# A change to a kernel

A Trainium2 kernel in raw Bass. Each change is traced through the code before it is run; then its result is given, and at the end why.

## The inputs

From the reference program:

~~~python
kernel_name = 'mk_adaln_ffn_d2_seqx_r2_0e5e32'
~~~

The reference program's inputs, by name, type and shape:

~~~text
x: float32 [32, 128, 1024]
itok_B_1_198: int32 [32]
itok_B_0_6: int32 [32]
L0_cond_weights: float32 [200, 128, 128]
L0_ffn_gate_w: float32 [64, 1024]
L0_ffn_wg: float32 [64, 1024, 384]
L0_ffn_wu: float32 [64, 1024, 384]
L0_ffn_wd: float32 [64, 384, 1024]
L1_cond_W: float32 [1024, 1024]
L1_cond_A: float32 [8, 16, 1024]
L1_cond_Bm: float32 [8, 1024, 16]
L1_cond_scalings: float32 [8]
L1_ffn_base_w: float32 [1024, 1024]
L1_ffn_base_b: float32 [1024]
L1_ffn_router_w: float32 [8, 1024]
L1_ffn_router_b: float32 [8]
L1_ffn_lora_A: float32 [8, 1024, 16]
L1_ffn_lora_B: float32 [8, 16, 1024]
~~~

## The kernel

This version passes the check below. Parts that the changes do not touch are left out, as marked.

~~~python
from contextlib import ExitStack
import concourse.bass as bass
from concourse import mybir
F32 = mybir.dt.float32
F32R = mybir.dt.float32r
BF16 = mybir.dt.bfloat16
I32 = mybir.dt.int32
ALU = mybir.AluOpType
ACT = mybir.ActivationFunctionType
AX_X = mybir.AxisListType.X
P = 128
NB = 32
D = 1024
E = 64
I = 384
CAP = 256
TOK = NB * P
NA = 8
R = 16
NX = D + NA + NA * R
# ... lines 21 to 24 left out
UN = 1536
NRAW = 4
# ... lines 27 to 36 stand in the diff
    def mark(self, ins):
        self.n += 1
        ins.then_inc(self.sem, 1)
        return self.n
    def link(self, ins):
        self.eng.wait_ge(self.sem, self.mark(ins))
def adaln_ffn_kernel(nc, x, cond, adap, w0, gate_w, wg, wu, wd, W, A, Bm, scal,
# ... lines 44 to 47 left out
    yd = nc.dram_tensor("yd", (TOK + P, D), F32, kind="Internal").ap()
    yd4 = yd.rearrange("t (f s) -> (t f) s", f=4)
    wdr = nc.dram_tensor("wdr", (TOK + P, E), F32, kind="Internal").ap()
    acc = nc.dram_tensor("accd", (TOK + P, D), F32, kind="Internal").ap()
# ... lines 52 to 55 left out
    with ExitStack() as ctx:
        def sb(name, shape, dt, stack=None):
            return (stack or ctx).enter_context(nc.sbuf_tensor(name, shape, dt))
        def sem(name):
            return ctx.enter_context(nc.semaphore(name))
        ps = ctx.enter_context(nc.psum_tensor("ps", [P, 8, 512], F32))
        def bank(b, a=0, z=512, p=P):
            return ps[0:p, b, a:z]
        ident = sb("ident", [P, P], F32)
# ... lines 65 to 67 left out
        slot = sb("slot", [P, 2], F32)
        dum = sb("dum", [P, 1], F32)
        pf = sb("pf", [P, 1], F32)
        t128 = sb("t128", [P, 2, E], F32)
        rowi = sb("rowi", [P, 2 * E], I32)
        toki = sb("toki", [P, 2 * E], I32)
# ... lines 74 to 77 left out
        f4 = sb("f4", [P, 2], F32)
# ... lines 79 to 81 left out
        raw = sb("raw", [P, NRAW, UN], F32, moe)
# ... lines 83 to 90 left out
        tokf = sb("tokf", [P, 4, 2], F32, moe)
# ... lines 92 to 94 left out
        sil = sb("sil", [P, CAP], F32, moe)
        prod = sb("prod", [P, CAP], F32, moe)
        G = sb("G", [P, 2, 2, P], F32, moe)
        Gj = sb("Gj", [P, 2, P], F32, moe)
        cnt = sb("cnt", [P, 2], F32, moe)
# ... lines 100 to 127 left out
        top8 = sb("m8", [P, 4, 8], F32, rt)
# ... lines 129 to 134 left out
        c0s = sb("c0s", [NB2, P + 2], BF16, rt)
        oh1 = sb("oh1", [NB2, CAP], BF16, rt)
        oh = sb("oh", [NB2, CAP], BF16, rt)
# ... lines 138 to 151 left out
        Xg = sb("Xg", [P, 2, 4, 256], F32, moe)
        XR = sb("XR", [P, 2, 4, 8, 32], F32, moe)
        XX = sb("XX", [P, 2, 8, 2 * CAP], F32R, moe)
# ... lines 155 to 165 left out
        BL = sb("BL", [P, 8, NX], F32R, pre)
        pre.close()
        def xin(i):
            n = i // 4
            if i % 4 < NS or n == NB // 4 - 1:
                return xt[:, i % 4, :]
            if n < 5:
                return xkA[:, n, :] if n < 2 else xkB[:, n - 2, :]
            return (xkC if n == 5 else xkD)[:, 0, :]
# ... lines 175 to 180 left out
        m8 = sb("m8a", [P, 2, NX], F32R)
# ... lines 182 to 185 left out
        xas = sb("xas", [P, P], F32)
# ... lines 187 to 190 left out
        z2 = sb("z2", [P, 14], F32)
# ... lines 192 to 211 left out
        def abank(f):
            return 3 + 4 * f
# ... lines 214 to 219 stand in the diff
        d_ts = [sem(f"d_ts{i}") for i in range(4)]
        d_wy = sem("d_wy")
        s_c0, s_oh, s_g0, s_rc = sem("s_c0"), sem("s_oh"), sem("s_g0"), sem("s_rc")
# ... lines 223 to 231 left out
        s_cte, s_cb, s_idx = sem("s_cte"), sem("s_cb"), sem("s_idx")
        d_raw = [sem(f"d_raw{i}") for i in range(NRAW)]
        s_H, s_L, s_up, s_dn = sem("s_H"), sem("s_L"), sem("s_up"), sem("s_dn")
        s_tq, s_f, s_c2, s_gs = sem("s_tq"), sem("s_f"), sem("s_c2"), sem("s_gs")
        s_hh, s_hl = sem("s_hh"), sem("s_hl")
        s_x0, s_h0 = sem("s_x0"), sem("s_h0")
        s_sl, s_hp, s_out, s_tok, s_wc = sem("s_sl"), sem("s_hp"), sem("s_out"), sem("s_tok"), sem("s_wc")
        d_g = [sem(f"d_g{i}") for i in range(2)]
        d_xg = [sem(f"d_xg{i}") for i in range(2)]
        d_wg = [sem(f"d_wg{i}") for i in range(2)]
        s_vt, s_vh, s_vl, s_i4, s_gwp = sem("s_vt"), sem("s_vh"), sem("s_vl"), sem("s_i4"), sem("s_gwp")
# ... lines 243 to 253 left out
        s_xh, s_xl = sem("s_xh"), sem("s_xl")
        s_xa, s_xat, s_xah, s_xal = sem("s_xa"), sem("s_xat"), sem("s_xah"), sem("s_xal")
# ... lines 256 to 264 stand in the diff
                pos[(k, e)] = len(units)
                units.append((k, e))
        for e in range(E):
            stream(["gA", "uA", "gB", "uB", "dA", "dB"] if e >= 2 else ["gA", "gB", "uA", "uB", "dA", "dB"], e)
        def unit_src(n):
            k, e = units[n]
            h = 0 if k[1] == "A" else 1
            if k[0] == "d":
                return wd[e].rearrange("(j p) h -> p j h", p=P)[:, :, h * 512:(h + 1) * 512]
            v = (wg if k[0] == "g" else wu)[e].rearrange("(p k) i -> p k i", k=8)
            return v[:, 4 * h:4 * h + 4, :]
# ... lines 276 to 281 stand in the diff
                eng.wait_ge(s_dn, 4 * (e + 1))
# ... lines 283 to 288 stand in the diff
            return 0 if j < 3 else 1 if j < 5 else 2
        def bcast(ap1, n):
# ... lines 291 to 293 left out
        def _(eng):
            def load_t(i):
                eng.dma_start(xin(i), x_r[i * P:(i + 1) * P, :]).then_inc(d_x[i % 4], 16)
# ... lines 297 to 303 left out
                eng.dma_start(scp[R * a:R * a + R, :],
                              scal[a:a + 1].rearrange("(a n) -> a n", a=1).to_broadcast([R, 1])).then_inc(d_bc, 16)
# ... lines 306 to 319 stand in the diff
                if i < NB:
                    if i >= 4:
                        eng.wait_ge(s_Y, 2 * (i - 3))
                        if i % 4 < NS:
                            eng.wait_ge(d_as[i % 4], 16 * (i // 4))
                    if i >= 3:
                        load_t(i)
                if i == NB - 1:
                    eng.wait_ge(s_zr, 1)
                    for dst in (yd, acc):
                        eng.dma_start(dst[TOK:TOK + P, :].rearrange("p (q s) -> p q s", q=4),
                                      zrow[:, :].unsqueeze(1).to_broadcast([P, 4, 256])).then_inc(d_z, 16)
                    eng.dma_start(wdr[TOK:TOK + P, :], zrow[:, 0:E]).then_inc(d_z, 16)
                    eng.dma_start(tab[E * NB:E * NB + 1, :], zrow[0:1, 0:P]).then_inc(d_z, 16)
                if i >= 1 and (i - 1) % 4 < NS:
# ... lines 335 to 357 stand in the diff
                        eng.dma_start(laR[:, :, e, :],
                                      lora_A[e].rearrange("(q p) r -> p q r", p=P)).then_inc(d_la, 16)
# ... lines 360 to 372 left out
            eng.wait_ge(s_L, len(units) - 2)
# ... lines 374 to 376 left out
            eng.wait_ge(s_L, len(units))
# ... lines 378 to 383 left out
            eng.dma_start(ar, A.rearrange("a r d -> (a r) d")).then_inc(d_ab, 16)
# ... lines 385 to 426 left out
            for t in range(4, NB + 6):
                if 6 <= t < NB + 5:
                    eng.wait_ge(s_fin, 2 * (t - 5))
                    eng.dma_start(out_r[(t - 6) * P:(t - 5) * P, :], osb[:, t % 3, :]).then_inc(d_o[t % 3], 16)
                if t < NB:
                    eng.dma_start(x1[:, t % 6, :], acc[t * P:(t + 1) * P, :]).then_inc(d_x1[t % 6], 16)
# ... lines 433 to 435 left out
            for n, g in enumerate((2, 0, 1)):
                a, z = CG[g][0], min(CG[g][1], D)
                eng.wait_ge(s_fin, 2 * t + 1 + n)
# ... lines 439 to 442 left out
        def _(eng):
            ch = Count(eng, s_pc)
# ... lines 445 to 457 left out
            for b in range(NB):
                if b >= 16:
                    eng.wait_ge(s_Y, 2 * (b - 15))
                eng.indirect_dma_start(wall[:, b % 16, :], None, w0_r,
                                       bass.IndirectOffsetOnAxis(ap=cidx[:, b:b + 1], axis=0))\
                   .then_inc(d_w[wgroup[b]], 16)
            ch.link(eng.memset(comp[:, :], 1.0))
            eng.affine_select(out=comp[:, :], in_=comp[:, :], compare_op=ALU.is_ge, fill=0.0,
                              base=-1, pattern=[[-1, P]], channel_multiplier=1)
# ... lines 467 to 498 stand in the diff
                    i = 2 * q + c
                    eng.indirect_dma_start(Xg[:, c, q, :], None, yd4,
                                           bass.IndirectOffsetOnAxis(ap=idx4[:, e % 4, i:i + 1], axis=0))\
                       .then_inc(d_xg[c], 16)
            def gather_w(e):
                if e >= 2:
                    eng.wait_ge(s_wc, e - 1)
                else:
                    eng.wait_ge(d_wy, 16 * NB // 4)
                for c in range(2):
                    eng.indirect_dma_start(Wg[:, e % 2, c, :], None, wdr,
                                           bass.IndirectOffsetOnAxis(ap=toki[:, c * E + e:c * E + e + 1], axis=0))\
                       .then_inc(d_wg[e % 2], 16)
            def scatter(e):
                if e >= 1:
                    eng.wait_ge(d_sc, 32 * e)
                else:
                    for s in range(2):
                        eng.wait_ge(d_ak[s], 16 * len(KEPT[s]))
                for c in range(2):
# ... lines 519 to 542 stand in the diff
                    gather_x(e + 2, 1)
                    gather_w(e + 2)
            eng.wait_ge(d_sc, 32 * E)
            def gather_a(t):
# ... lines 547 to 550 left out
                eng.indirect_dma_start(ats[:, t % 2, :], None, atd,
                                       bass.IndirectOffsetOnAxis(ap=aidx[:, t:t + 1], axis=0)).then_inc(d_ga[t % 2], 16)
            def gather_m(t):
                if t >= 2:
                    eng.wait_ge(s_k8, t - 1)
                eng.indirect_dma_start(m8[0:3 * R, t % 2, :].bitcast(F32), None, m8d,
                                       bass.IndirectOffsetOnAxis(ap=midx[0:3 * R, t:t + 1], axis=0))\
                   .then_inc(d_gm[t % 2], 16)
# ... lines 559 to 567 stand in the diff
            eng.wait_ge(d_bi, 32)
            def add_bias(t):
                eng.wait_ge(d_x1[t % 6], 16 * (t // 6 + 1))
                eng.tensor_tensor(x1[:, t % 6, :], x1[:, t % 6, :], bias[:, :], ALU.add).then_inc(s_pb, 1)
# ... lines 572 to 579 left out
        def _(eng):
# ... lines 581 to 637 left out
                           start=True, stop=True).then_inc(s_cum, 1)
            def direct_counts():
# ... lines 640 to 646 stand in the diff
                    mm = eng.matmul(ps[q, 1, P:P + E], macc[:, 0:NB, e], ones[:, 0:E], start=True, stop=True)
# ... lines 648 to 657 stand in the diff
                p, odd = divmod(i - 3, 2)
# ... lines 659 to 673 left out
            def keep_busy(n):
                for _ in range(n):
                    eng.matmul(bank(0, 0, P), ident[:, :], ident[:, :], start=True, stop=True)
            def turn_0():
                eng.wait_ge(s_yr, NB)
                direct_rows()
                keep_busy(8)
# ... lines 681 to 691 stand in the diff
                if e:
                    eng.wait_ge(s_vl, 2 * e + 2)
                for b in range(3):
# ... lines 695 to 697 left out
                    for g, kind in enumerate("gu"):
                        out = 2 * (n % 2) + g
                        for k in range(8):
                            u = pos[(kind + ("A" if k < 4 else "B"), e)]
                            if e == 0 and n == 0 and g == 0 and k % 4 == 0:
                                eng.wait_ge(s_vl, k // 4 + 1)
# ... lines 704 to 706 left out
                            wh, wl, xx = HR[:, s, o:o + P], LR[:, s, o:o + P], XX[:, e % 2, k, :]
                            if k == 0:
                                eng.matmul(bank(out), wh, xx, start=True, stop=False)
                                eng.matmul(bank(out, 0, CAP), wl, xx[:, 0:CAP], start=False, stop=False)
                            else:
# ... lines 712 to 718 stand in the diff
                    for o in range(4):
# ... lines 720 to 722 left out
                        s = (pos[("dA" if h == 0 else "dB", e)] + 2) % NHL
# ... lines 724 to 866 left out
        def _(eng):
# ... lines 868 to 901 left out
            def copy_c(q):
# ... lines 903 to 907 left out
                eng.activation(cb[:, q % 4, :], bank(6 + q % 2, P, 2 * P), ACT.Copy).then_inc(s_cte, 1)
# ... lines 909 to 912 left out
            def share(i):
                eng.wait_ge(s_rc, i + 1)
                eng.activation(wy[:, i, :], wm[:, i % 4, :], ACT.Copy, scale=rc[:, i % 4:i % 4 + 1]).then_inc(s_wy, 1)
# ... lines 916 to 921 left out
            eng.activation(gHL[:, :, 0:E], bank(4).rearrange("p (k e) -> p k e", k=8), ACT.Copy).then_inc(s_gh, 1)
            for i in range(NB + 8):
# ... lines 924 to 943 left out
                if 10 <= i < NB + 3 and (i - 10) % 4 == 0:
# ... lines 945 to 951 stand in the diff
                    eng.wait_ge(d_ak[1], 16 * len(KEPT[1]))
                if n >= NHL:
                    wait_retired(eng, n - NHL)
# ... lines 955 to 982 stand in the diff
                eng.wait_ge(s_up, n + 1)
                if n:
                    eng.wait_ge(s_hp, n)
                b0 = 2 * (n % 2)
                eng.activation(gu[:, :, :], ps[:, b0:b0 + 2, CAP:2 * CAP], ACT.Copy).then_inc(s_c2, 1)
            def silu(n):
                eng.wait_ge(s_gs, n + 1)
                eng.activation(sil[:, :], gu[:, 0, :], ACT.Silu).then_inc(s_sl, 1)
            def high_h(n):
                e, b = divmod(n, 3)
                eng.wait_ge(s_hp, n + 1)
                if e:
                    eng.wait_ge(s_dn, 4 * e)
                eng.activation(hH[:, b, :], prod[:, :], ACT.Copy).then_inc(s_hh, 1)
            def result(e, c, h):
                if e:
                    eng.wait_ge(d_sc, 32 * e)
                eng.wait_ge(s_wc, e + 1)
                eng.wait_ge(s_dn, 4 * e + 2 * c + h + 1)
                eng.activation(ot[:, c, h * 512:(h + 1) * 512], bank(4 + 2 * c + h), ACT.Copy,
                               scale=wcol[:, c * E + e:c * E + e + 1]).then_inc(s_out, 1)
            def high_w(j):
# ... lines 1005 to 1012 left out
                eng.activation(WH[:, j % 2, :, :], src, ACT.Copy).then_inc(s_wh, 1)
            def high_b(n):
# ... lines 1015 to 1018 left out
                else:
                    f, j = divmod(n - 1, 8)
                    eng.activation(BH[:, 4 * f:4 * f + 4, j * P:(j + 1) * P],
# ... lines 1022 to 1097 stand in the diff
                silu(3 * e + 1)
                high_h(3 * e + 1)
                if e + 1 < E:
                    split("uA", e + 1)
# ... lines 1102 to 1121 left out
            def high_m(j):
# ... lines 1123 to 1136 left out
                eng.activation(MH[:, k, 784 + R:NX + R], bank(b0 + 2, 0, NX - 784), ACT.Copy).then_inc(s_mh, 1)
            def high_t():
                for f in range(2):
                    eng.wait_ge(s_at, f + 1)
                    eng.activation(MH[:, 6, 0:D].rearrange("p (a k r) -> p k a r", a=NA, k=8)[:, 4 * f:4 * f + 4],
                                   bank(abank(f)).rearrange("p (k a r) -> p k a r", k=4, a=NA), ACT.Copy).then_inc(s_ath, 1)
# ... lines 1143 to 1185 left out
            eng.activation(lbH[:, :], lb, ACT.Copy).then_inc(s_lbh, 1)
# ... lines 1187 to 1201 left out
        def _(eng):
            ch = Count(eng, s_dv)
# ... lines 1204 to 1212 left out
            eng.tensor_scalar(cidx[:, :], condi[:, :], float(P), pf[:, 0:1], ALU.mult, ALU.add).then_inc(s_cidx, 1)
# ... lines 1214 to 1220 left out
            eng.tensor_tensor(gHL[:, :, E:2 * E], bank(4).rearrange("p (k e) -> p k e", k=8),
                              gHL[:, :, 0:E].bitcast(F32), ALU.subtract).then_inc(s_gl, 1)
            eng.wait_ge(d_bc, 16 * 9)
            eng.tensor_scalar(aidx[:, :], adi[:, :], float(P), pf[:, 0:1], ALU.mult, ALU.add)
            eng.tensor_scalar(pq[:, 0:1], pf[:, 0:1], float(R), float(P - R), ALU.is_ge, ALU.mult)
            ch.link(eng.tensor_scalar(pq[:, 1:2], pf[:, 0:1], float(2 * R), float(P - R), ALU.is_ge, ALU.mult))
# ... lines 1227 to 1233 stand in the diff
            def evac_q(i):
                if i >= NY:
                    eng.wait_ge(d_ys[i % NY], 16 * (i // NY))
                    eng.wait_ge(s_T, 2 * (i - NY) + 2)
# ... lines 1238 to 1240 left out
            def low_y(i, f):
# ... lines 1242 to 1244 left out
                eng.tensor_tensor(yTL[a], bank(2 + f).rearrange("p (k t) -> p k t", k=4), yTH[a].bitcast(F32),
                                  ALU.subtract).then_inc(s_yl, 1)
# ... lines 1247 to 1269 left out
            def weigh(i):
                b = i % 4
                eng.wait_ge(s_e, i + 1)
                if i >= 4:
                    eng.wait_ge(s_wy, i - 3)
                seen["w", i] = ch.mark(eng.scalar_tensor_tensor(
                    wm[:, b, :], zr[:, b, :], MARK, eb[:, b, :], ALU.is_ge, ALU.mult, accum_out=sm[:, b:b + 1]))
            def invert(i):
                eng.wait_ge(s_dv, seen["w", i])
                b = i % 4
                eng.reciprocal(rc[:, b:b + 1], sm[:, b:b + 1]).then_inc(s_rc, 1)
# ... lines 1281 to 1344 left out
            def direct_token(e):
                if e == 0:
                    for s in range(NY):
# ... lines 1348 to 1360 stand in the diff
                                  ALU.add).then_inc(s_tok, 2)
            def table_rows():
                eng.wait_ge(s_cb, NB // 2)
                ch.link(eng.tensor_tensor(tsum[:, :, :], tacc[:, :, 0:E], tacc[:, :, E:2 * E], ALU.add))
                eng.tensor_scalar(t128[:, :, :], tsum[:, :, :], float(P), None, ALU.mult)
                ch.link(eng.tensor_tensor(rowi[:, :].rearrange("p (c e) -> p c e", c=2), tsum[:, :, :], e32[:, :, :],
                                          ALU.add))
                eng.engine_nop().then_inc(s_idx, 1)
# ... lines 1369 to 1377 stand in the diff
                if n == 5:
                    eng.wait_ge(d_ak[0], 16 * len(KEPT[0]))
                if n == 6:
# ... lines 1381 to 1412 stand in the diff
                eng.tensor_tensor(gu[:, :, :], ps[:, b0:b0 + 2, 0:CAP], gu[:, :, :], ALU.add).then_inc(s_gs, 1)
            def product(n):
                eng.wait_ge(s_sl, n + 1)
                if n:
                    eng.wait_ge(s_hh, n)
                eng.tensor_tensor(prod[:, :], sil[:, :], gu[:, 1, :], ALU.mult).then_inc(s_hp, 1)
            def low_h(n):
                eng.wait_ge(s_hh, n + 1)
# ... lines 1421 to 1427 stand in the diff
                    seen["t", e] = ch.mark(ins)
            def token(e):
                eng.wait_ge(s_dv, seen["t", e])
                for c in range(2):
                    n = ch.mark(eng.tensor_scalar(tokf[:, e % 4, c:c + 1], t128[:, c, e:e + 1], cnt[:, c:c + 1],
                                                  dum[:, 0:1], ALU.add, ALU.min))
                eng.wait_ge(s_dv, n)
                eng.tensor_copy(toki[:, :].rearrange("p (c e) -> p c e", c=2)[:, :, e], tokf[:, e % 4, :])\
                   .then_inc(s_tok, 2)
            def column(e):
                eng.wait_ge(d_wg[e % 2], 32 * (e // 2 + 1))
                eng.tensor_copy(wcol[:, :].rearrange("p (c e) -> p c e", c=2)[:, :, e], Wg[:, e % 2, :, e])\
# ... lines 1440 to 1531 stand in the diff
                    if e + 2 < E:
                        index(e + 2)
                    low_x(e + 1, 0)
                    low_x(e + 1, 1)
# ... lines 1536 to 1553 left out
                if e == E - 1:
                    eng.wait_ge(s_up, 3 * E)
                    eng.wait_ge(s_bh, 1)
                    eng.tensor_tensor(BL[:, :, D + NA:NX], laR[:, :, :, :].rearrange("p q a r -> p q (a r)"),
                                      BH[:, :, D + NA:NX].bitcast(F32), ALU.subtract).then_inc(s_bl, 1)
# ... lines 1559 to 1563 left out
            for n in range(17):
                eng.wait_ge(s_bh, n + 2)
                if n == 0:
                    ins = eng.tensor_tensor(BL[:, :, D:D + NA], bank(0, 0, 64).rearrange("p (q a) -> p q a", q=8),
                                            BH[:, :, D:D + NA].bitcast(F32), ALU.subtract)
                else:
                    f, j = divmod(n - 1, 8)
                    a = (slice(None), slice(4 * f, 4 * f + 4), slice(j * P, (j + 1) * P))
                    ins = eng.tensor_tensor(BL[a], bank(n % 4).rearrange("p (q n) -> p q n", q=4),
                                            BH[a].bitcast(F32), ALU.subtract)
                ins.then_inc(s_bl, 1)
# ... lines 1575 to 1577 left out
            def low_m(j):
# ... lines 1579 to 1589 left out
                eng.tensor_tensor(ML[:, k, 784 + R:NX + R], bank(b0 + 2, 0, NX - 784),
                                  MH[:, k, 784 + R:NX + R].bitcast(F32), ALU.subtract).then_inc(s_ml, 1)
# ... lines 1592 to 1597 left out
            def low_t():
                for f in range(2):
                    eng.wait_ge(s_ath, f + 1)
                    a = (slice(None), slice(4 * f, 4 * f + 4))
                    eng.tensor_tensor(ML[:, 6, 0:D].rearrange("p (a k r) -> p k a r", a=NA, k=8)[a],
                                      bank(abank(f)).rearrange("p (k a r) -> p k a r", k=4, a=NA),
                                      MH[:, 6, 0:D].rearrange("p (a k r) -> p k a r", a=NA, k=8)[a].bitcast(F32),
                                      ALU.subtract).then_inc(s_atl, 1)
            def low_r(t):
# ... lines 1607 to 1609 left out
                eng.tensor_tensor(xtl(t).rearrange("p j (q t) -> p q j t", q=4), xr(t),
                                  xth(t).rearrange("p j (q t) -> p q j t", q=4).bitcast(F32),
                                  ALU.subtract).then_inc(s_xl, 1)
            eng.wait_ge(s_dn, 4 * E)
            low_w(1)
            for j in range(9):
# ... lines 1616 to 1620 left out
                low_m(j)
                if j + 2 < 9:
# ... lines 1623 to 1634 stand in the diff
                                bank(b2, o, o + R).unsqueeze(1).to_broadcast([P, 3, R])).then_inc(s_xa, 1)
            def low_a(t):
                eng.wait_ge(s_xah, t + 1)
                eng.tensor_tensor(xaS[2 * R:3 * R, :], ps[2 * R:3 * R, 6, 0:P], xaS[2 * R:3 * R, :].bitcast(F32),
                                  ALU.subtract).then_inc(s_xal, 1)
            def gate_of(t):
                b2, o = lbank(t) + 2, D - XA[0] + R * (1 - t % 2)
# ... lines 1642 to 1648 stand in the diff
                    eng.wait_ge(s_e2, t)
                ch.link(eng.tensor_scalar(z2[:, 0:NA], lg2[:, :], mx2[:, 0:1], ZMIN, ALU.subtract, ALU.max))
                eng.engine_nop().then_inc(s_z2, 1)
                ch.link(eng.max(t8[:, :], z2[:, :]))
# ... lines 1653 to 1660 left out
                eng.tensor_tensor(mg[:, :].rearrange("p (a r) -> p a r", a=NA),
                                  bank(b2, o + NA, o + NA + P).rearrange("p (a r) -> p a r", a=NA),
                                  gate[:, :].unsqueeze(2).to_broadcast([P, NA, R]), ALU.mult).then_inc(s_mg, 1)
# ... lines 1664 to 1667 left out
            def final(t):
                b0, s, o = lbank(t), t % 6, R * (1 - t % 2)
                eng.wait_ge(s_lo, t + 1)
                eng.wait_ge(s_pb, t + 1)
                if t >= 3:
                    eng.wait_ge(d_o[t % 3], 16 * (t // 3))
                eng.tensor_tensor(osb[:, t % 3, 0:784].rearrange("p (g n) -> p g n", g=2), ps[:, b0:b0 + 2, 0:392],
                                  x1[:, s, 0:784].rearrange("p (g n) -> p g n", g=2), ALU.add).then_inc(s_fin, 1)
                eng.tensor_tensor(osb[:, t % 3, 784:D], bank(b0 + 2, o, o + D - 784), x1[:, s, 784:D],
                                  ALU.add).then_inc(s_fin, 1)
            def final_last():
                t = NB - 1
                b0, s, o = lbank(t), t % 6, R * (1 - t % 2)
                eng.wait_ge(s_pb, t + 1)
                eng.wait_ge(d_o[t % 3], 16 * (t // 3))
                for n, g in enumerate((2, 0, 1)):
# ... lines 1684 to 1686 left out
                    eng.wait_ge(s_lo, t + 1 + n)
                    eng.tensor_tensor(osb[:, t % 3, a:z], bank(b0 + g, i, i + z - a), x1[:, s, a:z], ALU.add)\
                       .then_inc(s_fin, 1)
# ... lines 1690 to 1734 left out
~~~

## The check

Each version is built for the chip and then run in the instruction-level simulator with its race detector on. The run must end, and the outputs must be finite and agree with the reference within bounds. A version can fail by a data race, a semaphore race, a deadlock, NaN or inf, wrong values, a read of memory that it has not written, or a refusal by the build. The simulator fills memory that was never written with NaN and refuses most reads of bytes that still belong to an earlier tile.

## Change 1, to the kernel above

~~~diff
--- before.py
+++ after.py
@@ -27,10 +27,11 @@
 NHL = 8
 NY = 4
 NS = 3
-KEPT = ((5, 6, 7), (0, 1, 2, 3, 4))
+KEPT = ((5, 6), (0, 1, 2, 3, 4))
 ZMIN = -87.8
 MARK = 3.0e38
-NB2 = 2 * NB
+NDIR = 3
+NB2 = NDIR * NB
 class Count:
     def __init__(self, eng, sem):
         self.eng, self.sem, self.n = eng, sem, 0
@@ -214,6 +215,8 @@
         d_small, d_bc, d_gw, d_la = sem("d_small"), sem("d_bc"), sem("d_gw"), sem("d_la")
         d_z = sem("d_z")
         d_ak = [sem(f"d_ak{i}") for i in range(2)]
+        d_al = sem("d_al")
+        d_xr = [sem(f"d_xr{i}") for i in range(2)]
         d_x = [sem(f"d_x{i}") for i in range(4)]
         d_as = [sem(f"d_as{i}") for i in range(NS)]
         d_ys = [sem(f"d_ys{i}") for i in range(NY)]
@@ -256,9 +259,8 @@
         d_at, d_m8, s_xc, s_k8 = sem("d_at"), sem("d_m8"), sem("s_xc"), sem("s_k8")
         d_ga = [sem(f"d_ga{i}") for i in range(2)]
         d_gm = [sem(f"d_gm{i}") for i in range(2)]
-        s_mz, s_xz = sem("s_mz"), sem("s_xz")
         s_mm, s_z2, s_e2, s_mg, s_mt, s_mth, s_mtl = [sem(n) for n in ("s_mm", "s_z2", "s_e2", "s_mg", "s_mt", "s_mth", "s_mtl")]
-        s_lo, s_fin, s_pb, s_pad = sem("s_lo"), sem("s_fin"), sem("s_pb"), sem("s_pad")
+        s_lo, s_fin, s_pb = sem("s_lo"), sem("s_fin"), sem("s_pb")
         units, pos = [], {}
         def stream(kinds, e):
             for k in kinds:
@@ -276,6 +278,8 @@
         def unit_dst(n):
             j = 3 if units[n][0][0] == "d" else 4
             return raw[:, n % NRAW, :].rearrange("p (j c) -> p j c", j=j)
+        def parted(n):
+            return units[n][1] < 2 and units[n][0][0] != "d"
         def wait_retired(eng, n):
             k, e = units[n]
             if k[0] == "d":
@@ -283,6 +287,11 @@
             else:
                 eng.wait_ge(s_up, 3 * (e + 1))
         XB = [0, 1, 4, 5, 3]
+        def whole(e, c):
+            return Xg[:, c, :, :].rearrange("p q s -> p (q s)") if e == 0 else \
+                XR[:, c, :, :, :].rearrange("p q j t -> p (q j t)")
+        def spot(e, c):
+            return ((2, 3, 1)[e], (192 if e == 2 else 0) + c * (P + 2))
         def base(j):
             return xbA[:, j, :] if j < 3 else x1[:, XB[j - 3], :]
         def base_group(j):
@@ -306,14 +315,12 @@
             def load_unit(n):
                 if n >= NRAW:
                     eng.wait_ge(s_L, n - NRAW + 1)
-                if n < NRAW:
-                    k = units[n][0]
-                    v = (wg if k[0] == "g" else wu)[0].rearrange("(f a h j) i -> j h a f i", f=4, a=32, h=2)
-                    f0 = 0 if k[1] == "A" else 2
-                    d = raw[:, n, :].rearrange("p (f h i) -> p h f i", f=2, h=2)
+                k, e = units[n]
+                if parted(n):
+                    v = (wg if k[0] == "g" else wu)[e].rearrange("(f a h j) i -> h j a f i", f=4, a=32, h=2)
+                    d = raw[:, n % NRAW, :].rearrange("p (f i) -> p f i", f=4)
                     for j in range(4):
-                        for h in range(2):
-                            eng.dma_start(d[32 * j:32 * j + 32, h], v[j, h, :, f0:f0 + 2]).then_inc(d_raw[n], 16)
+                        eng.dma_start(d[32 * j:32 * j + 32], v[0 if k[1] == "A" else 1, j]).then_inc(d_raw[n % NRAW], 16)
                 else:
                     eng.dma_start(unit_dst(n), unit_src(n)).then_inc(d_raw[n % NRAW], 16)
             for i in range(NB + 1):
@@ -335,23 +342,24 @@
                     j = i - 1
                     eng.wait_ge(d_x[j % 4], 16 * (j // 4 + 1))
                     eng.dma_start(acc[j * P:(j + 1) * P, :], xt[:, j % 4, :]).then_inc(d_as[j % 4], 16)
-            def store_kept(n):
+            def store_kept(n, done):
                 i = 4 * n + NS
                 eng.wait_ge(d_x[NS], 16 * (n + 1))
-                eng.dma_start(acc[i * P:(i + 1) * P, :], xin(i)).then_inc(d_ak[0 if n in KEPT[0] else 1], 16)
+                eng.dma_start(acc[i * P:(i + 1) * P, :], xin(i)).then_inc(done, 16)
             for n in range(len(units)):
                 if n < NRAW:
                     i = NB - NRAW - 3 + n
                     eng.wait_ge(d_ys[i % NY], 16 * (i // NY + 1))
                 if n == NRAW:
-                    eng.wait_ge(d_xg[0], 16)
-                    eng.wait_ge(d_xg[1], 16)
-                    for k in KEPT[0]:
-                        store_kept(k)
+                    store_kept(NB // 4 - 1, d_al)
+                    for g in range(2):
+                        for k in KEPT[g]:
+                            store_kept(k, d_ak[g])
+                    for c in range(2):
+                        eng.wait_ge(d_xg[c], 16)
+                    for c in range(2):
+                        eng.wait_ge(d_xr[c], 16)
                 load_unit(n)
-                if n == NRAW + 1:
-                    for k in KEPT[1]:
-                        store_kept(k)
                 if n >= 100 and n % 4 == 0 and n < 100 + 4 * NA:
                     e = (n - 100) // 4
                     with nc.allow_non_contiguous_dma(reason="64-byte rows"):
@@ -467,32 +475,35 @@
             eng.iota(srow[:, :], [[1, CAP]], base=0, channel_multiplier=0,
                      allow_small_or_imprecise_dtypes=True).then_inc(s_cst, 1)
             def gather_tab(e):
-                if e == 2:
+                if e == NDIR:
                     for s in range(4):
                         eng.wait_ge(d_ts[s], 16 * (NB // 4))
                     eng.wait_ge(s_idx, 1)
-                if e >= 4:
+                if e >= NDIR + 2:
                     eng.wait_ge(s_tok, 2 * (e - 1))
                 for c in range(2):
                     eng.indirect_dma_start(G[:, e % 2, c, :], None, tab,
                                            bass.IndirectOffsetOnAxis(ap=rowi[:, c * E + e:c * E + e + 1], axis=0))\
                        .then_inc(d_g[e % 2], 16)
-            def gather_rows():
-                eng.wait_ge(d_z, 16 * 4)
-                for s in range(NY):
-                    eng.wait_ge(d_ys[s], 16 * len(range(s, NB, NY)))
-                for s in range(NS):
-                    eng.wait_ge(d_as[s], 16 * (NB // 4))
-                eng.wait_ge(s_tok, 2)
+            def gather_rows(e):
+                if e == 0:
+                    eng.wait_ge(d_z, 16 * 4)
+                    for s in range(NY):
+                        eng.wait_ge(d_ys[s], 16 * len(range(s, NB, NY)))
+                    for s in range(NS):
+                        eng.wait_ge(d_as[s], 16 * (NB // 4))
+                eng.wait_ge(s_tok, 2 * (e + 1))
                 for c in range(2):
-                    eng.indirect_dma_start(Xg[:, c, :, :].rearrange("p q s -> p (q s)"), None, yd,
-                                           bass.IndirectOffsetOnAxis(ap=toki[:, c * E:c * E + 1], axis=0))\
-                       .then_inc(d_xg[c], 16)
+                    if e == 1 and c == 1:
+                        eng.wait_ge(d_al, 16)
+                    eng.indirect_dma_start(whole(e, c), None, yd,
+                                           bass.IndirectOffsetOnAxis(ap=toki[:, c * E + e:c * E + e + 1], axis=0))\
+                       .then_inc((d_xr if e else d_xg)[c], 16)
             def gather_x(e, c):
                 if c == 0:
-                    eng.wait_ge(s_i4, e)
-                if e >= 2:
-                    eng.wait_ge(s_vt, 2 * (e - 2) + c + 1)
+                    eng.wait_ge(s_i4, e - 1)
+                if e >= 3:
+                    eng.wait_ge(s_vt, 2 * (e - 3) + c + 1)
                 else:
                     eng.wait_ge(s_x0, 2 * c + 2)
                 for q in range(4):
@@ -519,24 +530,18 @@
                     eng.wait_ge(s_out, 4 * e + 2 * c + 2)
                     eng.indirect_dma_start(acc, bass.IndirectOffsetOnAxis(ap=toki[:, c * E + e:c * E + e + 1], axis=0),
                                            ot[:, c, :], None, compute_op=ALU.add).then_inc(d_sc, 16)
-            gather_rows()
-            gather_x(1, 0)
-            gather_tab(2)
-            gather_x(1, 1)
+            gather_rows(0)
+            gather_rows(1)
+            gather_x(2, 0)
+            gather_x(2, 1)
             gather_tab(3)
             gather_w(0)
-            gather_x(2, 0)
-            gather_x(2, 1)
             gather_w(1)
-            gather_tab(4)
-            scatter(0)
-            gather_x(3, 0)
-            gather_x(3, 1)
-            gather_w(2)
-            gather_w(3)
-            for e in range(2, E + 1):
+            for e in range(1, E + 1):
                 if e < E - 3:
                     gather_tab(e + 3)
+                if e == 1:
+                    gather_w(2)
                 scatter(e - 1)
                 if e + 2 < E:
                     gather_x(e + 2, 0)
@@ -559,9 +564,7 @@
             gather_a(0)
             gather_a(1)
             eng.wait_ge(s_m, 9)
-            eng.memset(xas[:, :], 0.0).then_inc(s_xz, 1)
-            eng.memset(m8[:, :, :].bitcast(F32), 0.0).then_inc(s_mz, 1)
-            eng.wait_ge(s_mz, 1)
+            ch.link(eng.memset(m8[:, :, :].bitcast(F32), 0.0))
             eng.wait_ge(d_m8, 48)
             gather_m(0)
             gather_m(1)
@@ -640,7 +643,7 @@
                 eng.wait_ge(s_cst, 2)
                 eng.wait_ge(s_yq, NB)
                 eng.wait_ge(s_mask, 2 * NB)
-                for e in range(2):
+                for e in range(NDIR):
                     q = slice(e * NB, (e + 1) * NB)
                     eng.matmul(ps[q, 1, 0:P], macc[:, 1:NB + 1, e], tri[:, :], start=True, stop=False)
                     eng.matmul(ps[q, 1, 0:P], macc[:, 0:NB, e], comp[:, :], start=False, stop=True)
@@ -648,10 +651,11 @@
                 mm.then_inc(s_c0, 1)
             def direct_rows():
                 eng.wait_ge(s_oh, 1)
-                for e in range(2):
+                for e in range(NDIR):
                     q = slice(e * NB, (e + 1) * NB)
                     for c in range(2):
-                        mm = eng.matmul(bank(2 + e, c * CAP, c * CAP + P + 2), oh[q, c * P:(c + 1) * P], c0s[q, :],
+                        b, a = spot(e, c)
+                        mm = eng.matmul(bank(b, a, a + P + 2), oh[q, c * P:(c + 1) * P], c0s[q, :],
                                         start=True, stop=True)
                     mm.then_inc(s_g0, 1)
             for i in range(NB + 6):
@@ -681,11 +685,14 @@
                 eng.wait_ge(s_tok, 2)
                 keep_busy(16)
                 eng.wait_ge(s_cte, NB // 2)
+                turn_rows(0)
+            def turn_rows(e):
                 for c in range(2):
-                    v = Xg[:, c, :, :].rearrange("p q s -> p (q s)")
-                    eng.wait_ge(d_xg[c], 16)
+                    v = whole(e, c)
+                    eng.wait_ge((d_xr if e else d_xg)[c], 16)
                     for k in range(8):
-                        mm = eng.transpose(bank(4 + 2 * c + k // 4, (k % 4) * P, (k % 4 + 1) * P), v[:, k * P:(k + 1) * P], ident[:, :])
+                        i = 2 * (k % 4) + k // 4
+                        mm = eng.transpose(bank(4 + 2 * c + k // 4, (k % 4) * P, (k % 4 + 1) * P), v[:, i * P:(i + 1) * P], ident[:, :])
                         if k % 4 == 3:
                             mm.then_inc(s_x0, 1)
             def up(e):
@@ -712,7 +719,11 @@
                                 eng.matmul(bank(out, 0, CAP), wl, xx[:, 0:CAP], start=False, stop=False)
                                 mm = eng.matmul(bank(out), wh, xx, start=False, stop=(k == 7))
                     mm.then_inc(s_up, 1)
+                    if n == 0:
+                        turn_rows(1)
             def down(e):
+                if e == 0:
+                    eng.wait_ge(s_vl, 4)
                 eng.wait_ge(s_L, pos[("dB", e)] + 1)
                 for j in range(3):
                     eng.wait_ge(s_hl, 3 * e + j + 1)
@@ -945,7 +956,7 @@
                     store_w(i - 7)
             def split(k, e):
                 n = pos[(k, e)]
-                eng.wait_ge(d_raw[n % NRAW], 16 * (n // NRAW + 8))
+                eng.wait_ge(d_raw[n % NRAW], 16 * (n // NRAW + 1 + 3 * len([m for m in range(n % NRAW, n + 1, NRAW) if parted(m)])))
                 if n == 5:
                     eng.wait_ge(d_ak[0], 16 * len(KEPT[0]))
                 if n == 6:
@@ -955,28 +966,28 @@
                 eng.activation(HR[:, (n + 2) % NHL, :], raw[:, n % NRAW, :], ACT.Copy).then_inc(s_H, 1)
             def spread(e):
                 eng.wait_ge(s_tok, 2 * e + 2)
-                if e >= 5:
-                    eng.wait_ge(s_i4, e - 4)
+                if e >= 6:
+                    eng.wait_ge(s_i4, e - 5)
                 for q in range(4):
                     eng.activation(tq[0:32, e % 4, q, :], tokf[32 * q:32 * q + 32, e % 4, :], ACT.Copy)\
                        .then_inc(s_tq, 1)
-                eng.wait_ge(s_tq, 4 * e)
+                eng.wait_ge(s_tq, 4 * (e - 1))
                 for f in range(1, 4):
                     eng.activation(tq[32 * f:32 * f + 32, e % 4, :, :], tq[0:32, e % 4, :, :], ACT.Copy)\
                        .then_inc(s_f, 1)
-            def high_0(g, c):
+            def high_0(e, g, c):
                 n = 2 * c + g
-                eng.wait_ge(s_x0, n + 1)
-                eng.activation(XX[:, 0, 4 * g:4 * g + 4, c * P:(c + 1) * P],
-                               bank(4 + n).rearrange("p (j t) -> p j t", j=4), ACT.Copy).then_inc(s_h0, 1)
-            def high_x(e, c):
-                eng.wait_ge(s_vt, 2 * (e - 1) + c + 1)
-                if e == 1 and c == 0:
+                if e == 1 and n == 0:
                     eng.wait_ge(d_wy, 16 * NB // 4)
                     for s in range(4):
                         eng.wait_ge(d_ts[s], 16 * (NB // 4))
-                if e >= 2:
-                    eng.wait_ge(s_up, 3 * (e - 1))
+                    eng.wait_ge(s_idx, 1)
+                eng.wait_ge(s_x0, 4 * e + n + 1)
+                eng.activation(XX[:, e, 4 * g:4 * g + 4, c * P:(c + 1) * P],
+                               bank(4 + n).rearrange("p (j t) -> p j t", j=4), ACT.Copy).then_inc(s_h0, 1)
+            def high_x(e, c):
+                eng.wait_ge(s_vt, 2 * (e - 2) + c + 1)
+                eng.wait_ge(s_up, 3 * (e - 1))
                 eng.activation(XX[:, e % 2, :, c * P:(c + 1) * P].rearrange("p j (q t) -> p q j t", q=4), XR[:, c, :, :, :],
                                ACT.Copy).then_inc(s_vh, 1)
             def copy_2(n):
@@ -1022,76 +1033,45 @@
                                    bank(n % 4).rearrange("p (q n) -> p q n", q=4), ACT.Copy).then_inc(s_bh, 1)
             split("gA", 0)
             split("gB", 0)
+            split("uA", 0)
+            spread(2)
+            for g in range(2):
+                for c in range(2):
+                    high_0(0, g, c)
+            split("uB", 0)
             for i in range(NB - 4, NB):
                 share(i)
             store_w(NB - 1)
-            split("uA", 0)
-            spread(1)
+            eng.activation(sil[:, 0:1], pf[:, 0:1], ACT.Silu)
+            copy_2(0)
+            silu(0)
+            split("dA", 0)
+            high_h(0)
             for g in range(2):
                 for c in range(2):
-                    high_0(g, c)
-            split("uB", 0)
-            eng.activation(sil[:, 0:1], pf[:, 0:1], ACT.Silu)
-            copy_2(0)
-            split("dA", 0)
-            silu(0)
-            high_h(0)
+                    high_0(1, g, c)
             split("dB", 0)
             copy_2(1)
-            high_x(1, 0)
             silu(1)
             high_h(1)
+            split("gA", 1)
             copy_2(2)
-            spread(2)
             silu(2)
             high_h(2)
-            split("gA", 1)
-            high_x(1, 1)
-            for k in ("gB", "uA", "uB"):
+            for k in ("gB", "uA", "uB", "dA"):
                 split(k, 1)
-            for o in range(4):
-                result(0, o // 2, o % 2)
-            split("dA", 1)
-            copy_2(3)
-            spread(3)
-            silu(3)
-            high_h(3)
-            split("dB", 1)
-            copy_2(4)
-            split("gA", 2)
-            silu(4)
-            high_h(4)
-            copy_2(5)
-            high_x(2, 0)
-            silu(5)
-            high_x(2, 1)
-            high_h(5)
-            for k in ("uA", "gB", "uB", "dA"):
-                split(k, 2)
-            for e in range(2, E):
+            for e in range(1, E):
                 if e < E - 2:
                     spread(e + 2)
-                if e == 2:
-                    copy_2(6)
-                    result(1, 0, 0)
-                    silu(6)
-                    result(1, 0, 1)
-                    result(1, 1, 0)
-                    high_h(6)
-                    result(1, 1, 1)
-                    high_x(3, 0)
-                    split("dB", 2)
-                    high_x(3, 1)
-                else:
-                    for o in range(4):
-                        result(e - 1, o // 2, o % 2)
-                    if e < E - 1:
-                        high_x(e + 1, 0)
-                        high_x(e + 1, 1)
-                    split("dB", e)
-                    copy_2(3 * e)
-                    silu(3 * e)
-                    high_h(3 * e)
+                for o in range(4):
+                    result(e - 1, o // 2, o % 2)
+                if e < E - 1:
+                    high_x(e + 1, 0)
+                    high_x(e + 1, 1)
+                split("dB", e)
+                copy_2(3 * e)
+                silu(3 * e)
+                high_h(3 * e)
                 if e + 1 < E:
                     split("gA", e + 1)
                 copy_2(3 * e + 1)
@@ -1227,7 +1207,7 @@
             ch.link(eng.tensor_tensor(pq[:, 2:3], pq[:, 0:1], pq[:, 1:2], ALU.add))
             ch.link(eng.tensor_tensor(pq[:, 3:4], pq[:, 2:3], pf[:, 0:1], ALU.add))
             eng.tensor_scalar(midx[:, :], adi[:, :], float(R), pq[:, 3:4], ALU.mult, ALU.add)
-            for e in range(2):
+            for e in range(NDIR):
                 q = slice(e * NB, (e + 1) * NB)
                 for c in range(P, P + 2):
                     eng.tensor_scalar(c0s[q, c:c + 1], pf[q, 0:1], float(P), float(-(e + 1) * TOK), ALU.mult, ALU.add)
@@ -1348,13 +1328,13 @@
                         eng.wait_ge(d_ys[s], 16 * (NB // NY))
                 eng.wait_ge(s_g0, e + 1)
                 for c in range(2):
-                    a = c * CAP
-                    ins = eng.tensor_scalar(Gj[:, c, :], bank(2 + e, a, a + P), slot[:, c:c + 1], None,
+                    b, a = spot(e, c)
+                    ins = eng.tensor_scalar(Gj[:, c, :], bank(b, a, a + P), slot[:, c:c + 1], None,
                                             ALU.is_le, ALU.add, accum_out=cnt[:, c:c + 1])
                 ch.link(ins)
                 for c in range(2):
-                    a = c * CAP + P
-                    ins = eng.tensor_scalar(tokf[:, e, c:c + 1], bank(2 + e, a, a + 1), cnt[:, c:c + 1],
+                    b, a = spot(e, c)
+                    ins = eng.tensor_scalar(tokf[:, e, c:c + 1], bank(b, a + P, a + P + 1), cnt[:, c:c + 1],
                                             slot[:, 0:1], ALU.add, ALU.min)
                 ch.link(ins)
                 eng.tensor_scalar(toki[:, :].rearrange("p (c e) -> p c e", c=2)[:, :, e], tokf[:, e, :], float(TOK), None,
@@ -1369,9 +1349,6 @@
             direct_slots()
             direct_token(0)
             direct_token(1)
-            for i in range(NB - 4, NB):
-                weigh(i)
-                invert(i)
             def split(k, e):
                 n = pos[(k, e)]
                 eng.wait_ge(s_H, n + 1)
@@ -1381,32 +1358,33 @@
                     eng.wait_ge(d_ak[1], 16 * len(KEPT[1]))
                 eng.tensor_tensor(LR[:, (n + 2) % NHL, :], raw[:, n % NRAW, :], HR[:, (n + 2) % NHL, :].bitcast(F32),
                                   ALU.subtract).then_inc(s_L, 1)
-            def low_0(g, c):
+            def low_0(e, g, c):
                 n = 2 * c + g
-                eng.wait_ge(s_h0, 2 * g + c + 1)
+                eng.wait_ge(s_h0, 4 * e + 2 * g + c + 1)
                 lo, hi = CAP + c * P, c * P
-                mm = eng.tensor_tensor(XX[:, 0, 4 * g:4 * g + 4, lo:lo + P],
+                mm = eng.tensor_tensor(XX[:, e, 4 * g:4 * g + 4, lo:lo + P],
                                        bank(4 + n).rearrange("p (j t) -> p j t", j=4),
-                                       XX[:, 0, 4 * g:4 * g + 4, hi:hi + P].bitcast(F32), ALU.subtract)
+                                       XX[:, e, 4 * g:4 * g + 4, hi:hi + P].bitcast(F32), ALU.subtract)
                 if c == 1:
                     mm.then_inc(s_vl, 1)
             def turn_x(e, c):
-                eng.wait_ge(d_xg[c], 64 * e + 16)
-                if e == 1 and c == 0:
-                    eng.wait_ge(d_ak[0], 16 * len(KEPT[0]))
-                eng.wait_ge(s_vl, 2 * (e - 1) + c + 1)
+                eng.wait_ge(d_xg[c], 64 * (e - 1) + 16)
+                if e == 2:
+                    eng.wait_ge(s_x0, 4 + 2 * c + 2)
+                else:
+                    eng.wait_ge(s_vl, 2 * (e - 1) + c + 1)
                 eng.transpose(XR[:, c, :, :, :].rearrange("p q j t -> p (q j t)"),
                               Xg[:, c, :, :].rearrange("p q s -> p (q s)")).then_inc(s_vt, 1)
             def low_x(e, c):
-                eng.wait_ge(s_vh, 2 * (e - 1) + c + 1)
+                eng.wait_ge(s_vh, 2 * (e - 2) + c + 1)
                 lo, hi = CAP + c * P, c * P
                 eng.tensor_tensor(XX[:, e % 2, :, lo:lo + P].rearrange("p j (q t) -> p q j t", q=4), XR[:, c, :, :, :],
                                   XX[:, e % 2, :, hi:hi + P].rearrange("p j (q t) -> p q j t", q=4).bitcast(F32),
                                   ALU.subtract).then_inc(s_vl, 1)
             def index(e):
-                eng.wait_ge(s_f, 3 * e)
+                eng.wait_ge(s_f, 3 * (e - 1))
                 eng.tensor_scalar(idx4[:, e % 4, :], tq[:, e % 4, :, :].rearrange("p q c -> p (q c)"), 4.0,
-                                  f4[:, 1:2] if e == 1 else f4[:, 0:1], ALU.mult, ALU.add).then_inc(s_i4, 1)
+                                  f4[:, 1:2] if e < NDIR else f4[:, 0:1], ALU.mult, ALU.add).then_inc(s_i4, 1)
             def join(n):
                 b0 = 2 * (n % 2)
                 eng.wait_ge(s_c2, n + 1)
@@ -1421,7 +1399,7 @@
                 eng.tensor_tensor(hL[:, n % 3, :], prod[:, :], hH[:, n % 3, :].bitcast(F32), ALU.subtract)\
                    .then_inc(s_hl, 1)
             def count(e):
-                eng.wait_ge(d_g[e % 2], 32 * (e // 2))
+                eng.wait_ge(d_g[e % 2], 32 * ((e - NDIR) // 2 + 1))
                 for c in range(2):
                     ins = eng.tensor_scalar(Gj[:, c, :], G[:, e % 2, c, :], slot[:, c:c + 1], None,
                                             ALU.is_le, ALU.add, accum_out=cnt[:, c:c + 1])
@@ -1440,92 +1418,48 @@
                    .then_inc(s_wc, 1)
             split("gA", 0)
             split("gB", 0)
+            direct_token(2)
             split("uA", 0)
-            index(1)
+            index(2)
             for g in range(2):
                 for c in range(2):
-                    low_0(g, c)
+                    low_0(0, g, c)
             split("uB", 0)
+            for i in range(NB - 4, NB):
+                weigh(i)
+                invert(i)
             tiles(NB // 2 - 3)
             tiles(NB // 2 - 2)
             tiles(NB // 2 - 1)
             table_rows()
             join(0)
             product(0)
+            split("dA", 0)
             low_h(0)
-            turn_x(1, 0)
-            split("dA", 0)
+            for g in range(2):
+                for c in range(2):
+                    low_0(1, g, c)
             join(1)
             split("dB", 0)
             product(1)
-            count(2)
             low_h(1)
-            token(2)
+            count(3)
+            split("gA", 1)
+            token(3)
             join(2)
-            low_x(1, 0)
             product(2)
-            turn_x(1, 1)
             low_h(2)
-            index(2)
-            split("gA", 1)
-            low_x(1, 1)
             column(0)
-            for k in ("gB", "uA", "uB"):
+            column(1)
+            for k in ("gB", "uA", "uB", "dA"):
                 split(k, 1)
-            count(3)
-            token(3)
-            join(3)
-            split("dA", 1)
-            product(3)
-            low_h(3)
-            index(3)
-            split("dB", 1)
-            join(4)
-            split("gA", 2)
-            product(4)
-            turn_x(2, 0)
-            low_h(4)
-            turn_x(2, 1)
-            join(5)
-            low_x(2, 0)
-            product(5)
-            low_x(2, 1)
-            low_h(5)
-            column(1)
-            for k in ("uA", "gB", "uB"):
-                split(k, 2)
-            count(4)
-            token(4)
-            split("dA", 2)
-            join(6)
-            turn_x(3, 0)
-            product(6)
-            low_h(6)
-            turn_x(3, 1)
-            index(4)
-            low_x(3, 0)
-            split("dB", 2)
-            join(7)
-            count(5)
-            product(7)
-            token(5)
-            low_h(7)
-            low_x(3, 1)
-            column(2)
-            column(3)
-            split("gA", 3)
-            join(8)
-            product(8)
-            low_h(8)
-            for k in ("uA", "gB", "uB", "dA"):
-                split(k, 3)
             def low_w(j):
                 k = ORD[j]
                 eng.wait_ge(s_wh, j + 1)
                 src = wr(k) if k < 8 else bmR[:, :, :, :].rearrange("p q a r -> p q (a r)")
                 eng.tensor_tensor(WL[:, j % 2, :, :], src, WH[:, j % 2, :, :].bitcast(F32), ALU.subtract)\
                    .then_inc(s_wl, 1)
-            for e in range(3, E):
+            for e in range(1, E):
                 if e < E - 1:
                     turn_x(e + 1, 0)
                     turn_x(e + 1, 1)
@@ -1623,12 +1557,11 @@
                     low_w(j + 2)
                 if j == 2:
                     low_t()
-            eng.memset(z2[:, 8:14], 1e30).then_inc(s_pad, 1)
+            eng.memset(xas[:, :], 0.0)
+            ch.link(eng.memset(z2[:, 8:14], 1e30))
             def copy_3(t):
                 eng.wait_ge(s_mm, t + 1)
-                if t == 0:
-                    eng.wait_ge(s_xz, 1)
-                else:
+                if t:
                     eng.wait_ge(s_xat, t)
                 b2, o = lbank(t) + 2, 0 if t % 2 == 0 else 392 - R
                 eng.tensor_copy(xas[:, 0:3 * R].rearrange("p (h r) -> p h r", h=3),
@@ -1642,7 +1575,6 @@
                 eng.wait_ge(s_k8, t + 1)
                 if t == 0:
                     eng.wait_ge(d_bi, 32)
-                    eng.wait_ge(s_pad, 1)
                 ch.link(eng.tensor_tensor(lg2[:, :], bank(b2, o, o + NA), rb[:, :], ALU.add))
                 ch.link(eng.tensor_reduce(mx2[:, :], lg2[:, :], AX_X, ALU.max))
                 if t:
~~~

### Trace

1. The hunks, in the diff's order.
 - Constants: `KEPT[0]` loses 7, `NDIR = 3`, `NB2` goes from 64 to 96 (partitions of `c0s`, `oh1`, `oh`).
 - Semaphores: `d_al` and two `d_xr` come; `s_mz`, `s_xz`, `s_pad` go.
 - Helpers: `parted`, `whole` (`Xg` or `XR`), `spot` (banks 2, 3, 1).
 - Sync: four DMAs for each parted unit, on `d_raw`; kept stores precede unit 4; waits on `d_xr`.
 - Pool: `gather_rows(0/1)`; `gather_x` starts at expert 2, `gather_tab` at 3; the loop starts at 1; `xas` memset removed.
 - PE: three direct experts; `turn_rows(1)` inside `up(0)`; `down(0)` waits on `s_vl`.
 - ACT: `d_raw` target, `spread`, `high_0(e,..)`, `high_x` and the prelude.
 - DVE: `c0s` offsets, `direct_token(2)`, `low_0(e,..)`, `turn_x`, `low_x`, `index`, `count`, the prelude, and memsets of `xas` and `z2`.

2. Third direct expert, operands. `q` is 64:96. `matmul(ps[q, 1, 0:P], macc[:, 1:NB + 1, e], ...)` writes 32 partitions from 64, and `oh[q, ...]`, `c0s[q, :]` start at partition 64. The Trainium skill allows tile positions 0/32/64/96, so both are legal. Offset: `pf*128 - 3*4096` at partition 64+b is 128b - 4096, a multiple of 128 of at most 32 steps, exact in BF16 and the same as for experts 0 and 1.

3. `spot(2, c)` is bank 1, columns 192:322 and 322:452. Counts occupy 0:128 and 128:192, so there is no overlap and the end is below 512. Does PE write bank 1 while DVE still reads the counts? `direct_rows` waits `s_oh` first, and it is the only wait that covers both `c0s` and `oh`, which derive from those counts. Does `up(0)` overwrite bank 1 before `direct_token(2)` reads it? With g = 1 the output is bank 1, but g = 0 has waited for `s_vl` 1 and 2, raised by `low_0(0, ..)`, which follows `direct_token(2)` on the in-order DVE queue. Closed.

4. Weight layout. `"(f a h j) i -> h j a f i"`: 4·32·2·4 = 1024; `v[h, j]` is [32, 4, 384] and so is `d[32j:32j+32]` (1536 = 4·384). Partition 32j+a, chunk k = 4h+f holds row 256f+8a+4h+j. `turn_rows` takes block i = 2(k%4)+k//4 = 2f+h, column 256f+128h+32j+a of a `yd` row. Is that the same feature? For ordinary experts `turn_x` puts `yd` column 256f+32J+a on partition 32f+a, chunk J, against weight row 8p+k = 256f+8a+J. Hence `yd` column 256f+32J+a holds feature 256f+8a+J; with J = 4h+j the direct path gives 256f+8a+4h+j. Match. `parted` covers e < 2, exactly the experts that use `turn_rows`; expert 2 uses plain units and `turn_x`.

5. `d_raw` arithmetic. Parted units are 0–3 and 6–9. Slot 0: unit 0 target 16(1+3) = 64, unit 4 16(2+3) = 80, unit 8 16(3+6) = 144 = 64+16+64. Slot 2: unit 2 64, unit 6 16(2+6) = 128, unit 10 144. Each later load waits `s_L` n-3, so two units are never in flight on one slot.

6. `XR` as an early DMA target. `Xg` then `XR` are 8 KiB each, and `xt` holds four 4 KiB rows. The removed `turn_x` wait on `d_ak[0]` covered tiles 5, 6, 7; the new wait is `d_al`, tile 7 (i = 31, `xt[:, 3]`), before c = 1. Other `xt` rows are covered by `d_as` in `gather_rows(0)`. This agrees with `XR` lying over `xt`, but the allocation lines are left out. Tiles 5 and 6 still gate `split` of unit 5.

7. Does dropping 7 from `KEPT[0]` let `scatter(0)` accumulate before row tile 31 is in `acc`? Pool waited `d_al` ≥ 16 in `gather_rows(1)` earlier on its own queue. Closed.

8. Sync before unit 4: all kept stores are issued, then `d_xg` and `d_xr` are awaited. `gather_rows(1)` needs `s_tok` 4 and `d_al`; direct tokens 0 and 1 precede the DVE splits and `d_al` precedes the wait. No cycle. `d_xg` reaches 16 only by the first gather, as `gather_x(2, c)` waits `s_x0` 2c+2, itself after PE's wait.

9. Banks 4–7. `turn_rows(1)` follows the first `up(0)` block, which awaited `s_vl` 2: with c = 1 only, that is all four `low_0(0)` reads and, through `s_h0`, ACT's. Is `n` global, so that it runs once? `copy_2(3)` reads bank 2, so `2 * (n % 2)` needs the global n. `high_0(1)` waits 5..8 of `s_x0`, `low_0(1)` 5..8 of `s_h0`. `down(0)` awaits `s_vl` 4. `up(1)` awaits 4, `up(2)` 6: `low_x(2, c)` raises 5 and 6.

10. `XR` reuse: `turn_x(2, c)` waits `s_x0` 6 or 8 (PE has read `XR`) and `d_xg` 80 = 16+64. `turn_x(3, c)` waits 144 and `s_vl` 5+c. `gather_x(3, c)` waits `s_vt` c+1. `high_x(2)` waits `s_up` 3 before reusing `XX[:, 0]`.

11. Counters. `spread(2)`: `s_tok` 6, `s_tq` 4; `index(2)`: `s_f` 3; `gather_x(2)`: `s_i4` 1. `spread(6)` waits `s_i4` 1, the read of slot 2. `count(3)`: 32 on `d_g[1]`; `count(4)`: 32 on `d_g[0]`; `count(5)`: 64. `gather_tab(5)` waits `s_tok` 8, which is `token(3)`.

12. Prelude order. Before the loop at e = 1: `token(3)`, `index(2)`, columns 0–1, joins 0–2, splits to dA of 1; the old state before e = 3 was tokens to 5, index to 4, columns to 3, joins to 8. The shift is two throughout. Unit 4: ACT splits it after `silu(0)`, DVE after `product(0)`, which needs only `silu`. Unit 5: ACT splits before `copy_2(1)`; DVE's `join(1)` waits for that. `gather_w(2)` waits `column(0)` and precedes `scatter(0)`, so the loop's following column is fed.

13. `weigh`/`invert` and `share` of 28–31 now follow `low_0(0)` and `high_0(0)`. Could `XX[:, 0]` or the first `HR`/`LR` slots cover `wm`, `zr` or `eb`? Those allocations are left out. `XX[:, 1]` is guarded by `d_wy`, `d_ts` and `s_idx`. Progress holds: `weigh(31)` needs `s_wy` 28, from earlier shares. This stays a possibility only.

14. Tail. `xas` is zeroed on DVE before `copy_3(0)` on the same in-order queue, with `ch.link` on the `z2` memset after it; `low_m(8)` precedes both. Pool links its `m8` memset. `z2[:, 8:14]` is ready before `gate_of`, so `s_pad` is not needed. Semaphores: three added, three removed.

15. No printed line breaks. The riskiest new access is the gather of expert 1 into `XR`, closed by `eng.wait_ge(d_al, 16)` with the `d_as` waits. The residue is the unseen overlay in step 13 and tail waits not shown. The forecast is a pass.

Verdict before the run: it passes the check (chance of passing: 74 in 100).

### Result

The version passed the check. It also gave the right result on a Trainium2 chip.

## Why change 1 passed

A near version failed with a data race:

~~~text
PsumBankConflict: PSUM bank conflict (core 0): PE WRITE(ps) and the earlier PE WRITE(ps) both use PSUM bank 2, partitions 0-31, and nothing orders them: the earlier instruction is PE instruction #675 and engine PE is only synchronized with PE instructions through #670. PSUM collision: two Tensor Engine matmuls from different row tiles (stationary operands at SBUF partitions 0 and 64, tiling mode 32x128) write the same PSUM bank quadrant (partitions 0-127 and 0-127) without ordering. The PE array runs different row tiles of one tiling mode concurrently; on trn2 this is NRT error 1004 (PSUM_COLLISION) at 4 or more fp32 columns per matmul and silently wrong sums at 1-2 columns.
[cut]
~~~

From that version to this one:

~~~diff
--- before.py
+++ after.py
@@ -292,5 +292,5 @@
                 XR[:, c, :, :, :].rearrange("p q j t -> p (q j t)")
         def spot(e, c):
-            return (2 + e, c * (P + 2)) if e < 2 else (2 + c, 2 * (P + 2))
+            return ((2, 3, 1)[e], (192 if e == 2 else 0) + c * (P + 2))
         def base(j):
             return xbA[:, j, :] if j < 3 else x1[:, XB[j - 3], :]
~~~

The place where it could most easily have broken is the third direct expert's output bank. In `direct_rows` expert e takes its stationary operand from `oh[q, c * P:(c + 1) * P]` with `q = slice(e * NB, (e + 1) * NB)`, so experts 0, 1 and 2 start at partitions 0, 32 and 64: three row tiles. All write 128 output partitions, with no wait between experts.

The rule, from the message and the PSUM page of the Trainium skill: different row tiles of one tiling mode run concurrently and must not write one PSUM bank quadrant unordered.

`return ((2, 3, 1)[e], (192 if e == 2 else 0) + c * (P + 2))` gives each expert its own bank: 2, 3 and 1. Expert 2's columns 192:322 and 322:452 clear the counts at 0:192.

The near version's `(2 + c, 2 * (P + 2))` put expert 2 in banks 2 and 3, at columns 260:390, disjoint from the other experts' 0:260. The message names row tiles at partitions 0 and 64 in bank 2, which are experts 0 and 2; disjoint columns did not help.

Bank 1 also received the count matmuls, whose stationary operand `macc[:, ...]` is not cut to a row tile and whose outputs start at partitions 0, 32 and 64, but `eng.wait_ge(s_oh, 1)` stands before the rows, likely ordering them through the readers of those counts.

The trace in hindsight. The forecast was right, but the deciding risk was closed only in part. Step 3 tested bank 1 for column overlap, DVE readers and `up(0)`, and never asked whether experts at partitions 0, 32 and 64 share a bank as concurrent row tiles. Step 2 named the tile positions and stopped at legality.

Recounted: columns 322:452, `d_raw` targets 64, 80, 144 and 128, `d_xg` 80 and 144 all hold.

Step 3's claim that `s_oh` covers the count readers rests on left-out lines, as do steps 6 and 13 on the `XR` and `XX` overlays; step 13 left its doubt open. The result settles those doubts: the simulator's race detector found nothing, and the chip's result was right.

To carry over. When a change adds matmuls whose stationary operands start at another 32-partition row, check that no unordered matmul from a different row tile writes the same PSUM bank and quadrant; disjoint columns are not enough.
